# A change to a kernel

A Trainium2 kernel in raw Bass. Each change is traced through the code before it is run; then its result is given, and at the end why.

## The inputs

From the reference program:

~~~python
kernel_name = 'mk_perceiver_d1_seqx_r4_58ed81'
~~~

The reference program's inputs, by name, type and shape:

~~~text
x: float32 [16, 64, 256]
ctx_1024: float32 [16, 1601, 256]
L0_xattn_Wq: float32 [256, 1024]
L0_xattn_Wk: float32 [256, 1024]
L0_xattn_Wv: float32 [256, 1024]
L0_xattn_Wk_ip: float32 [256, 1024]
L0_xattn_Wv_ip: float32 [256, 1024]
L0_xattn_Wk_ap: float32 [256, 1024]
L0_xattn_Wv_ap: float32 [256, 1024]
L0_xattn_Wo: float32 [1024, 256]
L0_xattn_bo: float32 [256]
L0_xattn_rel_k: float32 [33, 64]
L0_xattn_rel_v: float32 [33, 64]
L0_xattn_alpha: float32 []
L0_xattn_beta: float32 []
L0_attn_w_attn: float32 [256, 768]
L0_attn_b_attn: float32 [768]
L0_attn_w_proj: float32 [256, 256]
L0_attn_b_proj: float32 [256]
L0_ffn_gate_w: float32 [8, 256]
L0_ffn_w1: float32 [8, 256, 256]
L0_ffn_b1: float32 [8, 256]
L0_ffn_w2: float32 [8, 256, 256]
L0_ffn_b2: float32 [8, 256]
L0_ffn_w3: float32 [8, 256, 256]
L0_ffn_b3: float32 [8, 256]
L0_ffn_sw1: float32 [512, 256]
L0_ffn_sw2: float32 [512, 256]
L0_ffn_sw3: float32 [256, 512]
~~~

## The kernel

This version passes the check below. Parts that the changes do not touch are left out, as marked.

~~~python
from contextlib import ExitStack
import math
import numpy as np
import concourse.bass as bass
from concourse import mybir
from concourse.alu_op_type import AluOpType as ALU
F32 = mybir.dt.float32
F16 = mybir.dt.float16
ACT = mybir.ActivationFunctionType
X = mybir.AxisListType.X
P = 128
B, NQ, D = 16, 64, 256
T = B * NQ
TT = T // P
KD = D // P
H, HD = 16, 64
INNER = H * HD
PAIRS = H // 2
TXT, IMG, CTX = 77, 16, 1601
TI = TXT + IMG
EVEN = TI // 16 * 16
AUD = CTX - TI
NCH = -(-AUD // P)
# ... lines 24 to 31 left out
SA, SW, SP = 16.0, 256.0, 4096.0
# ... lines 33 to 38 left out
def split_hi(act, hi, src, scale):
    return act.activation(hi, src, ACT.Copy, scale=scale)
def split_lo(dve, lo, src, hi, scale):
    return dve.scalar_tensor_tensor(out=lo, in0=src, scalar=scale, in1=hi, op0=ALU.mult, op1=ALU.subtract)
def split_hi_in_place(act, hi, src, scale, scaled):
    act.activation(src, src, ACT.Copy, scale=scale).then_inc(scaled[0], 1)
    act.wait_ge(*scaled)
    return act.activation(hi, src, ACT.Copy)
class Mem:
    def __init__(self, nc, ctx, side="left"):
        self.nc, self.ctx, self.side, self.sems = nc, ctx, side, []
    def sb(self, name, shape, dt=F32):
        return self.ctx.enter_context(self.nc.sbuf_tensor(name, shape, dt, side=self.side))
    def ps(self, name, shape, dt=F32):
        return self.ctx.enter_context(self.nc.psum_tensor(name, shape, dt))
    def sem(self, name):
        handle = self.ctx.enter_context(self.nc.semaphore(name))
        self.sems.append(handle)
        return handle
def make_identity(pool, ident, made):
    pool.memset(ident, 0.0).then_inc(made, 1)
    pool.wait_ge(made, 1)
    pool.affine_select(out=ident, in_=ident, compare_op=ALU.not_equal, fill=1.0, base=0,
                       pattern=[[-1, ident.shape[1]]], channel_multiplier=1).then_inc(made, 1)
class Norm:
    def __init__(self, m, name):
        self.stats = m.sb(name + "_stats", [P, TT, 6])
        self.mean_var = m.sb(name + "_mean_var", [P, TT, 2])
        self.rstd = m.sb(name + "_rstd", [P, TT])
        self.power = m.sb(name + "_power", [P, TT])
        self.stats_ready = m.sem(name + "_stats_ready")
        self.moments_ready = m.sem(name + "_moments_ready")
        self.rstd_ready = m.sem(name + "_rstd_ready")
        self.xn_ready = m.sem(name + "_xn_ready")
    def pool(self, pool):
        pool.memset(self.power[:, :], -0.5).then_inc(self.rstd_ready, 1)
        pool.wait_ge(self.moments_ready, TT)
        pool.tensor_scalar(self.rstd[:, :], self.mean_var[:, :, 1], EPS, None, ALU.add).then_inc(self.rstd_ready, 1)
        pool.wait_ge(self.rstd_ready, 2)
        pool.tensor_tensor(self.rstd[:, :], self.rstd[:, :], self.power[:, :], ALU.pow).then_inc(self.rstd_ready, 1)
    def tile_statistics(self, dve, x, t):
        dve.bn_stats(self.stats[:, t, :], x[:, t, :]).then_inc(self.stats_ready, 1)
    def moments(self, dve):
        for t in range(TT):
            dve.wait_ge(self.stats_ready, t + 1)
            dve.bn_aggr(self.mean_var[:, t, :], self.stats[:, t, :]).then_inc(self.moments_ready, 1)
    def normalize(self, dve, xn, x):
        dve.wait_ge(self.rstd_ready, 3)
        for t in range(TT):
            dve.tensor_scalar(xn[:, t, :], x[:, t, :], self.mean_var[:, t, 0:1], self.rstd[:, t:t + 1],
                              ALU.subtract, ALU.mult).then_inc(self.xn_ready, 1)
def weight_rows(w):
    return w.rearrange("(k p) n -> p k n", p=P)
class AudioWeights:
    def __init__(self, m):
        self.wkT = [m.sb(f"wkT_{n}", [P, PAIRS, D], F16) for n in "hl"]
        self.wv = [m.sb(f"wv_{n}", [P, KD, INNER], F16) for n in "hl"]
        self.gains = m.sb("gains", [P, 2])
class AudioContext:
    def __init__(self, m, ctx):
        self.nat = m.sb("ctx_nat", [P, B, D])
        self.loaded = m.sem("nat_loaded")
        self.ctx = ctx.rearrange("b j d -> (b j d)")
    def load(self, sp, at, tail_at):
        sp.dma_start(self.nat[:, 0:NCH - 1, :], self.ctx[bass.ds(at, (NCH - 1) * P * D)].rearrange("(p c d) -> p c d", p=P, d=D)).then_inc(self.loaded, 16)
        sp.dma_start(self.nat[0:TAIL, NCH - 1, :], self.ctx[bass.ds(tail_at, TAIL * D)].rearrange("(p d) -> p d", p=TAIL)).then_inc(self.loaded, 16)
    def load_first(self, sp):
        self.load(sp, TI * D, TI * D + (NCH - 1) * P * D)
class RelativeTables:
    def __init__(self, m):
        self.kT = [m.sb(f"relkT_{n}", [P, NREL], F16) for n in "hl"]
        self.far = m.sb("far", [P, 2, TXT])
class QueryDiagonals:
    def __init__(self, m, q):
        self.tiles = [[m.sb(f"q_diag_{n}{i}", [P, PAIRS, P], F16) for n in "hl"] for i in range(2)]
        self.rows = m.sb("q_rows", [P, 2, 2, PAIRS, NQ], F16)
        self.q = q
        self.zeroed = m.sem("q_diag_zeroed")
        self.loaded = m.sem("q_rows_loaded")
        self.ready = m.sem("q_diag_ready")
    def zero(self, pool):
        for parity in range(2):
            for s in range(2):
                pool.memset(self.tiles[parity][s][:, :, :], 0.0).then_inc(self.zeroed, 1)
    def load(self, sp, b):
        for s in range(2):
            sp.dma_start(self.rows[:, b % 2, s, :, :].rearrange("p m q -> p (m q)"), self.q[s, b]).then_inc(self.loaded, 16)
    def block(self, b, s, e):
        h = slice(e * HD, (e + 1) * HD)
        return self.tiles[b % 2][s][h, :, h], self.rows[h, b % 2, s, :, :]
class Front:
    def __init__(self, m):
        C, F = NCH * D, KD * PAIRS * P
        whole = m.sb("front", [P, 2 * B * PAIRS * NQ], F16)
        self.qT = [whole[:, s * B * PAIRS * NQ:(s + 1) * B * PAIRS * NQ].rearrange("p (b m q) -> p b m q", b=B, m=PAIRS) for s in range(2)]
# ... lines 134 to 139 stand in the diff
        self.csplit_hi, self.csplit_lo = m.sem("csplit_hi"), m.sem("csplit_lo")
def by_k(bank):
    return bank[:, 0:KD * P].rearrange("p (k q) -> p k q", k=KD)
def ctx_chunks(j):
    if 2 * j + 2 < NCH:
        return [(slice(0, P), slice(2 * j, 2 * j + 2))]
    return [(slice(0, P), slice(2 * j, 2 * j + 1)), (slice(0, TAIL), slice(2 * j + 1, 2 * j + 2))]
def project(nc, m, a, scr, x, ident, audio, rel, queries, context, front):
    qT = front.qT
    xn = m.sb("xn_a", [P, TT, D])
    xnT = [m.sb(f"xnT_a{s}", [P, KD, T], F16) for s in "hl"]
    ctx_ti = context.nat[0:TI, :, :]
    txtT = [m.sb(f"txtT_{s}", [P, KD, B, TXT], F16) for s in "hl"]
    imgT = [m.sb(f"imgT_{s}", [P, KD, B, IMG], F16) for s in "hl"]
    staged = [m.sb(f"staged{i}", [P, KD, INNER]) for i in range(2)]
    names = ["Wq", "Wk", "Wk_ip", "Wv", "Wv_ip"]
    W = {n: [m.sb(f"{n}_{s}", [P, KD, INNER], F16) for s in "hl"] for n in names[2:]}
    W["Wq"] = [w[:, :, :].rearrange("p m d -> p (m d)").rearrange("p (k n) -> p k n", k=KD) for w in audio.wkT]
    W["Wk"] = audio.wv
    loads = names + ["Wk_ap", "Wv_ap"]
    VB = 4
    KT = m.sb("KT", [P, B, 2, PAIRS, TI], F16)
# ... lines 162 to 168 left out
    norm = Norm(m, "norm_a")
# ... lines 170 to 189 left out
    NPREP = NCH // 2
    REL_BANK, FOLD_BANKS = 3, (1, 2, 3)
    XN, CT, Q, K = 0, TT // 2, TT // 2 + B // 2, TT // 2 + B // 2 + 2 * PAIRS
    G = 4
    NK = B // G + 1
# ... lines 195 to 197 left out
    block = m.ctx.enter_context(nc.Block())
    @block.sync
    def _(sp):
        sp.dma_start(x[:, :, :], a["x"].rearrange("(t b) q d -> (b q) t d", b=2)).then_inc(x_loaded, 16)
        for n, name in enumerate(loads):
            if n >= 2:
                sp.wait_ge(w_lo, n - 1)
            sp.dma_start(staged[n % 2][:, :, :], weight_rows(a[name])).then_inc(w_loaded[name], 16)
            if n == 0:
                for rows in (slice(0, EVEN), slice(EVEN, TI)):
                    sp.dma_start(ctx_ti[rows, :, :], a["ctx"][:, rows, :].rearrange("b j d -> j b d")).then_inc(ctx_loaded, 16)
            if n == 1:
# ... lines 210 to 212 left out
                for c, ab in enumerate(("alpha", "beta")):
                    sp.dma_start(audio.gains[:, c:c + 1], a[ab].rearrange("(a b) -> a b", a=1).broadcast_to([P, 1])).then_inc(ab_loaded, 16)
                sp.wait_ge(zeros_made, 1)
                for slot in range(4):
                    sp.dma_start(scr["skew_p"][slot], zeros[:, :]).then_inc(pads_stored, 16)
# ... lines 218 to 227 left out
        HALF = PAIRS // 2
        for half in range(2):
            sp.wait_ge(job_hi, K + (half + 1) * HALF * NK)
            sp.wait_ge(job_lo, K + (half + 1) * HALF * NK)
            for s in range(2):
                dst = scr["kt"].rearrange("b p (s m j) -> p b s m j", s=2, m=PAIRS)[:, :, s, half * HALF:(half + 1) * HALF, :]
                sp.dma_start(dst, KT[:, :, s, half * HALF:(half + 1) * HALF, :]).then_inc(kt_stored, 16)
        row = 0
        for c, (_, _, _, n) in enumerate(v_chunks):
# ... lines 237 to 255 left out
    def _(pool):
# ... lines 257 to 289 left out
        src = bank[:, (CT + g) % 8, 0:4 * TI].rearrange("p (k b j) -> p k b j", k=KD, b=2)
        return src[:, :, :, 0:TXT], src[:, :, :, TXT:TI]
    @block.tensor
    def _(pe):
# ... lines 294 to 338 left out
        for c, (name, src, at, rows) in enumerate(v_chunks):
# ... lines 340 to 368 left out
    def _(act):
        def hi(job, dst, src, scale):
# ... lines 371 to 392 left out
        for i in range(0, PAIRS):
            for n in range(NK):
                src, dst = (bank[:, (n + 4) % 8, 0:G * TXT], KT[:, n * G:(n + 1) * G, 0, :, 0:TXT]) if n < NK - 1 else \
# ... lines 396 to 400 left out
        for c, (_, _, _, rows) in enumerate(v_chunks):
# ... lines 402 to 415 left out
            elif g in range(PAIRS // 2):
                act.wait_ge(wk_turned, g + 1)
                src, dst = wk_job(g)
                split_hi(act, dst[0], src, SW).then_inc(wk_hi, 1)
            elif g == PAIRS // 2:
                act.wait_ge(w_loaded["Wv_ap"], 16)
                split_hi_in_place(act, audio.wv[0][:, :, :], staged[0][:, :, :], SW, (w_scaled, 6)).then_inc(w_hi, 1)
                act.wait_ge(v_loaded, 16)
                split_hi(act, v_heads[:, 0, :].rearrange("r (h d) -> r h d", h=H), v_rows[:, :].unsqueeze(1).broadcast_to([NREL, H, HD]), SA).then_inc(relv_hi, 1)
        act.wait_ge(ab_loaded, 32)
        act.activation(audio.gains[:, :], audio.gains[:, :], ACT.Tanh).then_inc(tanh_ready, 1)
        for p in range(PAIRS):
            act.wait_ge(front.fold_ready, p + 1)
            split_hi(act, front.qf[0][:, :, p, :], by_k(bank[:, FOLD_BANKS[p % 3], :]), SA / (SA * SW)).then_inc(front.fold_hi, 1)
    @block.vector
    def _(dve):
        def lo(job, dst, src, hi_, scale):
            dve.wait_ge(job_hi, job)
            split_lo(dve, dst, src, hi_, scale).then_inc(job_lo, 1)
# ... lines 435 to 440 left out
        dve.tensor_tensor(W[names[0]][1][:, :, :], staged[0][:, :, :], W[names[0]][0][:, :, :], ALU.subtract).then_inc(w_lo, 1)
# ... lines 442 to 450 left out
        for i in range(0, PAIRS // 4):
            for u in range(4):
                for n in range(2):
                    job = Q + 2 * u + n
                    dst = [q[:, n * (B // 2):(n + 1) * (B // 2), i * 4 + u, :] for q in qT]
                    lo(i * 8 + (job + 1), dst[1], bank[:, job % 8, :].rearrange("p (b q) -> p b q", q=NQ), dst[0], SCALE * SA / (SA * SW))
        for i in range(0, PAIRS):
            for n in range(NK):
                if n < NK - 1:
                    src, dst = bank[:, (n + 4) % 8, 0:G * TXT], [KT[:, n * G:(n + 1) * G, s, :, 0:TXT] for s in range(2)]
                else:
                    src, dst = bank[:, (n + 4) % 8, 0:B * IMG], [KT[:, :, s, :, TXT:TI] for s in range(2)]
                dst = [d[:, :, bass.ds(i, 1), :].squeeze(2) for d in dst]
# ... lines 464 to 466 left out
        for c, (_, _, _, rows) in enumerate(v_chunks):
            if c >= VB:
                dve.wait_ge(v_stored[c % VB], 16 * (c // VB))
            for n in range(2):
                job = V + 2 * c + n
                io = [v_out[c % VB][0:rows, s, n * 512:(n + 1) * 512] for s in range(2)]
                lo(job + 1, io[1], bank[0:rows, (4 + (job - V) % 5) % 8, :], io[0], SA / (SA * SW))
            g = c - NPREP
            if c < NPREP:
                dve.wait_ge(front.csplit_hi, c + 1)
                for ps, cs in ctx_chunks(c):
                    ins = split_lo(dve, front.ctx_s[1][ps, cs, :], context.nat[ps, cs, :], front.ctx_s[0][ps, cs, :], SA)
                ins.then_inc(front.csplit_lo, 1)
            elif g in range(PAIRS // 2):
                dve.wait_ge(wk_hi, g + 1)
                src, dst = wk_job(g)
                split_lo(dve, dst[1], src, dst[0], SW).then_inc(wk_lo, 1)
            if g == 0:
                dve.wait_ge(queries.zeroed, 4)
                dve.wait_ge(queries.loaded, 64)
            if g in (0, 1, 2, 3):
                for e in range(2):
                    dst, src = queries.block(g // 2, g % 2, e)
                    dve.tensor_copy(dst, src).then_inc(queries.ready, 1)
            if g == PAIRS // 2:
                dve.wait_ge(relv_hi, 1)
                split_lo(dve, v_heads[:, 1, :].rearrange("r (h d) -> r h d", h=H), v_rows[:, :].unsqueeze(1).broadcast_to([NREL, H, HD]),
                         v_heads[:, 0, :].rearrange("r (h d) -> r h d", h=H), SA).then_inc(relv_lo, 1)
        for p in range(PAIRS):
            dve.wait_ge(front.fold_hi, p + 1)
            split_lo(dve, front.qf[1][:, :, p, :], by_k(bank[:, FOLD_BANKS[p % 3], :]), front.qf[0][:, :, p, :], SA / (SA * SW)).then_inc(front.fold_lo, 1)
        dve.wait_ge(tanh_ready, 1)
# ... lines 499 to 505 stand in the diff
    ctx_s = [front.ctx_s, [m.sb(f"ctx_{s}1", [P, NCH, D], F16) for s in "hl"]]
    ctxT = [front.ctxT, [m.sb(f"ctxT_{s}1", [P, NCH, KD, P], F16) for s in "hl"]]
    qf = front.qf
    prob = m.sb("prob", [P, AUD])
    prob_s = [[m.sb(f"prob_{s}{i}", [P, NCH * P], F16) for s in "hl"] for i in range(2)]
    PT = [[m.sb(f"probT_{s}{i}", [P, NCH, P], F16) for s in "hl"] for i in range(2)]
    BD = queries.tiles
    u_sb = m.sb("u_sb", [P, D])
    UT = [m.sb(f"uT_{s}", [P, KD, P], F16) for s in "hl"]
# ... lines 515 to 527 left out
    PTt = [m.sb(f"tprobT_{s}", [KV, 2, 512], F16) for s in "hl"]
# ... lines 529 to 546 left out
    u_ready, rden_ready, u_normed = m.sem("u_ready"), m.sem("rden_ready"), m.sem("u_normed")
# ... lines 548 to 552 left out
    csplit_hi, csplit_lo = front.csplit_hi, front.csplit_lo
# ... lines 554 to 560 left out
    block = m.ctx.enter_context(nc.Block())
# ... lines 562 to 564 left out
    LAST = B * PAIRS
# ... lines 566 to 583 left out
    def _(sp):
# ... lines 585 to 597 left out
        def store_scores(b, half):
            sp.wait_ge(ext_ready, 2 * (2 * b + half + 1))
            sp.dma_start(scr["skew_r"][b, half], ext[half][:, :, :].rearrange("q x m -> q (x m)")).then_inc(ext_stored, 16)
# ... lines 601 to 619 left out
        def turn_high(r):
            if r == 0:
                sp.wait_ge(pad_zeroed, 4)
            if r >= 2:
                sp.wait_ge(u_ready, r - 1)
# ... lines 625 to 629 left out
        def turn_ctx(b, j):
            if b == 1 and j == 0:
                sp.wait_ge(ctx_pad_zeroed, 4)
            sp.wait_ge(csplit_lo, b * NPREP + j + 1)
            for s in range(2):
                sp.dma_start_transpose(ctxT[b % 2][s][:, 2 * j:2 * j + 2, :, :].rearrange("d c k j -> d (c k) j"),
                                       ctx_s[b % 2][s][:, 2 * j:2 * j + 2, :].rearrange("j c d -> j (c d)")).then_inc(ctxt_loaded[j // 2], 16)
        sp.dma_start(Vb[TI:KV, :, :].rearrange("j s n -> j (s n)"), scr["relv"]).then_inc(relv_loaded, 16)
# ... lines 638 to 643 left out
        def body(b, parity, left):
# ... lines 645 to 649 left out
            prepared = (b + 2) * NPREP
            for p in range(PAIRS):
# ... lines 652 to 656 left out
                if r + 2 < LAST:
# ... lines 658 to 662 left out
                if r + 2 < LAST:
                    turn_low(r + 2)
                for j in pieces_at(r)[2]:
                    turn_ctx(b + 1, j)
                if p == 1 and b:
                    sp.wait_ge(td_ready, 2 * b)
                    load_v(vt_at, vi_at)
                if p == 2 and left:
                    sp.wait_ge(ta_ready, 2 * b + 2)
                    load_kt(kt_at)
                if p == 2 and left > 1:
# ... lines 674 to 679 stand in the diff
        batches(sp, body)
    @block.gpsimd
    def _(pool):
        for s in range(2):
            pool.memset(ctx_s[1][s][96:P, NCH - 1, :], 0.0).then_inc(ctx_pad_zeroed, 1)
        pool.wait_ge(ctx_pad_zeroed, 4)
        for i in range(2):
            for s in range(2):
                pool.memset(prob_s[i][s][:, AUD:NCH * P], 0.0).then_inc(pad_zeroed, 1)
        pool.memset(OT[:, :, :], 0.0).then_inc(ot_added, 1)
        def prob_lo(r):
            if r >= 2:
                pool.wait_ge(pt_loaded[r % 2], 32 * (r // 2))
            hi, lo = prob_s[r % 2]
            for n, c in enumerate(HALVES):
                pool.wait_ge(psplit_hi, 2 * r + n + 1)
                pool.tensor_tensor(lo[:, c], prob[:, c], hi[:, c], ALU.subtract).then_inc(psplit_lo, 1)
        def extend(b, half):
            n = 2 * b + half + 1
            t = ext[half]
            pool.wait_ge(ext_mid, n)
            pool.tensor_copy(t[:, 0:REL0, :], t[:, REL0:REL0 + 1, :].broadcast_to([P, REL0, 4])).then_inc(ext_ready, 1)
            pool.tensor_copy(t[:, REL1:EXT, :], t[:, REL1 - 1:REL1, :].broadcast_to([P, EXT - REL1, 4])).then_inc(ext_ready, 1)
        def shift(b, half):
# ... lines 704 to 706 left out
            pool.tensor_tensor(text, text, tmax[:, 0, :].unsqueeze(1).broadcast_to([P, TXT, 4]), ALU.subtract).then_inc(ts_ready, 1)
            pool.tensor_tensor(image, image, tmax[:, 1, :].unsqueeze(1).broadcast_to([P, IMG, 4]), ALU.subtract).then_inc(ts_ready, 1)
        def add_relative(b, half):
# ... lines 710 to 712 left out
            pool.tensor_tensor(text, text, Rq[half][:, :, :], ALU.add).then_inc(r_added, 1)
        def scale(b, half):
# ... lines 715 to 718 left out
            pool.tensor_tensor(text, text, tsum[:, 0, :].unsqueeze(1).broadcast_to([P, TXT, 4]), ALU.mult).then_inc(tp_ready, 1)
            pool.tensor_tensor(image, image, tsum[:, 1, :].unsqueeze(1).broadcast_to([P, IMG, 4]), ALU.mult).then_inc(tp_ready, 1)
# ... lines 721 to 723 left out
            pool.tensor_tensor(far_prob[:, :, :, :], text.unsqueeze(1).broadcast_to([P, 2, TXT, 4]),
                               rel.far[:, :, :].unsqueeze(3).broadcast_to([P, 2, TXT, 4]), ALU.mult).then_inc(far_ready, 1)
# ... lines 726 to 742 left out
    def _(pe):
# ... lines 744 to 837 left out
        def body(b, parity, left):
            for p in range(PAIRS):
                r = b * 8 + p
                if p == 0:
                    pe.wait_ge(csplit_lo, (b + 1) * NPREP)
                prob_ctx(r, parity, 0)
                if left:
                    if p == 0:
                        pe.wait_ge(queries.ready, (b + 2) * 4)
# ... lines 847 to 866 left out
    def _(act):
# ... lines 868 to 879 left out
        def u_hi(r):
            act.wait_ge(ut_ready, r + 1)
            split_hi(act, UT[0][:, :, :], M0_k, SA).then_inc(ut_hi, 1)
# ... lines 883 to 886 left out
        def fold_hi_(count, p, bank=M0):
            act.wait_ge(fold_ready, count)
            split_hi(act, qf[0][:, :, p, :], by_k(bank), SA / (SA * SW)).then_inc(fold_hi, 1)
# ... lines 890 to 893 left out
        def body(b, parity, left):
            for p in range(PAIRS):
                r = b * 8 + p
                if r + 2 < LAST:
                    prob_exp(r + 2)
                if left:
                    fold_hi_((b + 1) * 8 + (p + 1), p)
                if r + 2 < LAST:
# ... lines 902 to 908 left out
                if p in TURN_AT:
                    half = TURN_AT.index(p)
                    act.wait_ge(tc_ready, 2 * b + half + 1)
                    split_hi(act, PTt[0][:, half, :], M1[0:KV, :], SP).then_inc(ptt_hi, 1)
                u_hi(r)
                turned, target, pieces = pieces_at(r + 1)
                for j in pieces:
                    if j == 0:
# ... lines 917 to 922 stand in the diff
                    act.wait_ge(queries.loaded, (b + 3) * 32)
                    for e in range(2):
                        dst, src = queries.block(b + 2, half, e)
                        act.activation(dst, src, ACT.Copy).then_inc(queries.ready, 1)
                if p in MAX_AT:
                    half = MAX_AT.index(p)
                    act.wait_ge(ts_ready, 2 * (2 * b + half + 1))
                    act.activation(tprob[half][:, 0:TI, :], tprob[half][:, 0:TI, :], ACT.Exp).then_inc(te_ready, 1)
        batches(act, body)
    @block.vector
    def _(dve):
        def row_max(r, n):
            dve.wait_ge(scores_ready, r * 3 + (n + 1))
            dve.tensor_reduce(maxes[:, n:n + 1], S[:, n, 0:width(n)], X, ALU.max).then_inc(maxes_ready, 1)
            if n == SB - 1:
# ... lines 938 to 940 left out
                dve.tensor_scalar(negmax[:, :], top[:, :], -1 / (SA * SA), math.log(SP), ALU.mult, ALU.add).then_inc(negmax_ready, 1)
        def u_lo(r):
            dve.wait_ge(ut_hi, r + 1)
            split_lo(dve, UT[1][:, :, :], M0_k, UT[0][:, :, :], SA).then_inc(ut_lo, 1)
        def u_norm(r, p):
# ... lines 946 to 948 left out
            dve.wait_ge(u_ready, r + 1)
            dve.tensor_scalar(u_sb[:, :], Ub[:, 0:D], rden[:, 0:1], gains[:, 1:2], ALU.mult, ALU.mult).then_inc(u_normed, 1)
        def add_heads(b, pairs, src, scale):
            for e in range(2):
                h = slice(e * HD, (e + 1) * HD)
                dst = OT[h, pairs, bass.ds(b * NQ, NQ)]
                ins = dve.scalar_tensor_tensor(out=dst, in0=src[h, :, h], scalar=scale, in1=dst, op0=ALU.mult, op1=ALU.add)
            return ins
        def add_audio(b, r, p):
# ... lines 958 to 960 left out
            add_heads(b, slice(p, p + 1), M0[:, 0:P].unsqueeze(1), 1 / (SA * SW)).then_inc(ot_added, 1)
        def fold_lo_(count, p, bank=M0):
            dve.wait_ge(fold_hi, count)
            split_lo(dve, qf[1][:, :, p, :], by_k(bank), qf[0][:, :, p, :], SA / (SA * SW)).then_inc(fold_lo, 1)
        def ctx_lo(count, j, parity):
            hi, lo = ctx_s[parity]
# ... lines 967 to 969 left out
            ins.then_inc(csplit_lo, 1)
# ... lines 971 to 974 left out
        def text_sums(b, half):
# ... lines 976 to 978 left out
            dve.tensor_reduce(tsum[:, 1, :], tprob[half][:, TXT:TI, :].rearrange("p x m -> p m x"), X, ALU.add).then_inc(tsum_ready, 1)
# ... lines 980 to 983 left out
        def text_ends(b, half):
            dve.wait_ge(far_ready, 2 * b + half + 1)
            ends = tprob[half][:, TI:KV:NREL - 1, :]
            dve.tensor_reduce(ends, far_prob[:, :, :, :].rearrange("p c x m -> p c m x"), X, ALU.add).then_inc(ends_ready, 1)
        def text_add(b, half, r):
            dve.wait_ge(td_ready, 2 * b + half + 1)
            dve.wait_ge(ot_added, r + 1)
            add_heads(b, slice(4 * half, 4 * half + 4), M2[:, :].rearrange("p (q c) -> p q c", q=4), 1 / (SP * SA)).then_inc(text_added, 1)
        def text(b, r, p):
            if p in TURN_AT:
                half = TURN_AT.index(p)
                dve.wait_ge(ptt_hi, 2 * b + half + 1)
                split_lo(dve, PTt[1][:, half, :], M1[0:KV, :], PTt[0][:, half, :], SP).then_inc(ptt_lo, 1)
# ... lines 997 to 1001 left out
            for n in range(SB):
                row_max(r, n)
        for n in range(SB):
            row_max(2, n)
        def body(b, parity, left):
            for p in range(PAIRS):
                r = b * 8 + p
# ... lines 1009 to 1014 stand in the diff
                    text_max(b, MAX_AT.index(p))
                if p - 1 in SUMS_AT:
                    text_ends(b, SUMS_AT.index(p - 1))
                if left:
                    fold_lo_((b + 1) * 8 + (p + 1), p)
                u_norm(r, p)
                text(b, r, p)
                follows = r + 3 < LAST
                if follows:
                    row_max(r + 3, 0)
                u_lo(r)
                if follows:
                    row_max(r + 3, 1)
                add_audio(b, r, p)
# ... lines 1029 to 1097 stand in the diff
            dve.scalar_tensor_tensor(out=x[:, t, :], in0=bank[:, t, 0:D], scalar=1 / (SA * SW), in1=x[:, t, :],
                                     op0=ALU.mult, op1=ALU.add).then_inc(x_ready, 1)
            dve.wait_ge(x_ready, t + 1)
            norm.tile_statistics(dve, x, t)
# ... lines 1102 to 1110 stand in the diff
            mm.then_inc(y_ready, 1)
class TurnedTokens:
    def __init__(self, m, name, bank):
        self.T = [m.sb(f"{name}_T{s}", [P, KD, T], F16) for s in "hl"]
        self.bank = bank
        self.ready, self.hi, self.lo = m.sem(name + "_turned"), m.sem(name + "_T_hi"), m.sem(name + "_T_lo")
    def tensor(self, pe, xn, xn_ready, ident):
        for g in range(TT // 2):
            pe.wait_ge(xn_ready, 2 * g + 2)
            for k in range(KD):
                for t in range(2):
                    at = (2 * k + t) * P
                    mm = pe.transpose(self.bank[:, g, at:at + P], xn[:, 2 * g + t, k * P:(k + 1) * P], ident[:, :])
            mm.then_inc(self.ready, 1)
    def io(self, g, s):
        return self.T[s][:, :, g * 2 * P:(g + 1) * 2 * P], self.bank[:, g, :].rearrange("p (k t) -> p k t", k=KD)
    def scalar(self, act):
        for g in range(TT // 2):
            act.wait_ge(self.ready, g + 1)
            split_hi(act, *self.io(g, 0), SA).then_inc(self.hi, 1)
    def vector(self, dve):
        for g in range(TT // 2):
            dve.wait_ge(self.hi, g + 1)
            dst, src = self.io(g, 1)
            split_lo(dve, dst, src, self.io(g, 0)[0], SA).then_inc(self.lo, 1)
def self_attention(nc, m, a, x, weights, norm, next_norm, ident, used):
    SH, SHD, G = 16, D // 16, 8
# ... lines 1138 to 1141 left out
    wp = [m.sb(f"w_proj_{s}", [P, KD, D], F16) for s in "hl"]
# ... lines 1143 to 1156 left out
    oT = [m.sb(f"self_oT_{s}", [P, KD, T], F16) for s in "hl"]
    swapped = [m.sb(f"xn_b_swapped_{s}", [P, KD, T], F16) for s in "hl"]
# ... lines 1159 to 1175 left out
    xb_ready, y_ready, y_added = m.sem("xb2_ready"), m.sem("self_y_ready"), m.sem("x2_ready")
    block = m.ctx.enter_context(nc.Block())
# ... lines 1178 to 1180 left out
    def _(sp):
        sp.dma_start(b_rows[:, :], a["b_attn"][0:2 * D].rearrange("(m p) -> m p", p=P)).then_inc(b_loaded, 16)
        sp.dma_start(b_v[:, :], a["b_attn"][2 * D:3 * D].rearrange("(o n) -> o n", o=1).broadcast_to([P, D])).then_inc(bv_loaded, 16)
        sp.dma_start(b_p[:, :], a["b_proj"].rearrange("(o n) -> o n", o=1).broadcast_to([P, D])).then_inc(bp_loaded, 16)
        sp.dma_start(wp_f[:, :, :], weight_rows(a["w_proj"])).then_inc(wp_loaded, 16)
        for sem in used:
            sp.sem_clear(sem)
    @block.gpsimd
    def _(pool):
        pool.memset(spread[:, :], 1.0).then_inc(mask_ready, 1)
        pool.wait_ge(mask_ready, 1)
        pool.affine_select(out=spread[:, :], in_=spread[:, :], compare_op=ALU.is_ge, fill=0.0, base=0,
                           pattern=[[-SHD, G]], channel_multiplier=1).then_inc(mask_ready, 1)
        pool.wait_ge(mask_ready, 2)
        pool.affine_select(out=spread[:, :], in_=spread[:, :], compare_op=ALU.is_ge, fill=0.0, base=SHD - 1,
                           pattern=[[SHD, G]], channel_multiplier=-1).then_inc(mask_ready, 1)
        pool.memset(vd[:, :, :, :, :], 0.0).then_inc(vd_cleared, 1)
        pool.wait_ge(mask_ready, 3)
        pool.wait_ge(qk_out, NQK)
        for u in range(TT * NG):
            t, g = divmod(u, NG)
            if u >= AHEAD:
                pool.wait_ge(s_ready, u - (AHEAD - 1))
            for e in range(2):
                k = qk[:, NG + g, (2 * t + e) * NQ:(2 * t + e + 1) * NQ]
                pool.tensor_tensor(kd[(2 * u + e) % (2 * AHEAD)][:, :, :], k.unsqueeze(1).broadcast_to([P, G, NQ]),
                                   spread[:, :].unsqueeze(2).broadcast_to([P, G, NQ]), ALU.mult).then_inc(kd_ready, 1)
            if u == 0:
                pool.wait_ge(norm.xn_ready, TT)
                pool.wait_ge(bp_loaded, 16)
                pool.tensor_tensor(x[:, :, :], x[:, :, :], b_p[:, :].unsqueeze(1).broadcast_to([P, TT, D]), ALU.add).then_inc(xb_ready, 1)
        next_norm.pool(pool)
    @block.tensor
    def _(pe):
        turned.tensor(pe, xn, norm.xn_ready, ident)
        pe.wait_ge(b_loaded, 16)
        pe.transpose(bank[:, 4, 0:4], b_rows[:, :], ident[0:4, 0:4]).then_inc(bias_turned, 1)
        pe.wait_ge(turned.lo, TT // 2)
        pe.wait_ge(weights.lo, 1)
        for job in range(NQK):
            c, n = divmod(job, 2)
            if job >= 3:
                pe.wait_ge(qk_out, job - 2)
            if job == 0:
                pe.wait_ge(bias_ready, 1)
            for k in range(KD):
                mm = mm3(pe, bank[:, 4 + job % 3, :], [x_[:, k, c * P:(c + 1) * P] for x_ in w],
                         [x_[:, k, n * 512:(n + 1) * 512] for x_ in turned.T], k == 0, k == KD - 1)
            mm.then_inc(qk_ready, 1)
        for job in range(2 * TT):
# ... lines 1231 to 1235 left out
            for k in range(KD):
                lhs = [x_[:, k, t * P:(t + 1) * P] for x_ in (swapped if other else turned.T)]
                mm = mm3(pe, bank[:, job % 2, 0:D], lhs, [x_[:, k, 2 * D:3 * D] for x_ in w], k == 0, k == KD - 1)
            mm.then_inc(v_ready, 1)
        def scores(u):
# ... lines 1241 to 1244 left out
            for e in range(2):
                h = slice(e * NQ, (e + 1) * NQ)
# ... lines 1247 to 1297 left out
    def _(act):
# ... lines 1299 to 1329 left out
    def _(dve):
# ... lines 1331 to 1333 left out
        for src, dst in zip(turned.T, swapped):
            src, dst = [v[:, :, :].rearrange("p k (t e q) -> p (k t) e q", e=2, q=NQ) for v in (src, dst)]
# ... lines 1336 to 1391 left out
def experts(nc, m, a, x, norm, out, ident):
    E, HID, SHID = 8, 256, 512
    KH, KS = HID // P, SHID // P
    HALF = T // 2
# ... lines 1396 to 1398 left out
    gate = [m.sb(f"gate_{s}", [P, KD, E], F16) for s in "hl"]
# ... lines 1400 to 1403 left out
    before = m.sb("before", [P, E, E])
# ... lines 1405 to 1410 left out
    wT = [m.sb(f"gate_T{s}", [E, T], F16) for s in "hl"]
# ... lines 1412 to 1415 left out
    we = [[m.sb(f"expert_{s}{i}", [P, 3, KD, HID], F16) for s in "hl"] for i in range(2)]
    sf = m.sb("shared_f", [P, 3, 1024])
    ws = [m.sb(f"shared_w_{s}", [P, 3, 1024], F16) for s in "hl"]
    ta = [m.sb(f"ta{i}", [P, KH, HALF]) for i in range(2)]
    tb = [m.sb(f"tb{i}", [P, KH, HALF]) for i in range(2)]
    hT = [[m.sb(f"hT_{s}{i}", [P, KH, HALF], F16) for s in "hl"] for i in range(2)]
    acc = m.sb("acc", [P, KD, T])
    sg = m.sb("shared_prod", [P, KS, HALF])
    sh = [m.sb(f"shared_prod_{s}", [P, KS, HALF], F16) for s in "hl"]
# ... lines 1425 to 1445 left out
    block = m.ctx.enter_context(nc.Block())
# ... lines 1447 to 1459 left out
    def _(sp):
        sp.dma_start(sf[:, 0, :].rearrange("p (j d) -> p j d", j=KS), a["sw1"].rearrange("(j p) d -> p j d", p=P)).then_inc(shared_loaded, 16)
        sp.dma_start(sf[:, 1, :].rearrange("p (j d) -> p j d", j=KS), a["sw2"].rearrange("(j p) d -> p j d", p=P)).then_inc(shared_loaded, 16)
        sp.dma_start(sf[:, 2, :].rearrange("p (k i) -> p k i", k=KD), a["sw3"].rearrange("(k p) i -> p k i", p=P)).then_inc(shared_loaded, 16)
        sp.dma_start(gate_rows[:, :], a["gate_w"]).then_inc(gate_loaded, 16)
        for n, b in enumerate(("b1", "b2", "b3")):
            sp.dma_start(bias_rows[n * E * KH:(n + 1) * E * KH, :], a[b].rearrange("e (k p) -> (e k) p", p=P)).then_inc(bias_loaded, 16)
        def load_expert(at, parity):
            for n, w in enumerate(names):
                flat = a[w].rearrange("e h d -> (e h d)")[bass.ds(at, HID * D)]
                sp.dma_start(wf[parity][:, n, :, :], flat.rearrange("(k p d) -> p k d", k=KH, p=P)).then_inc(wf_loaded[parity], 16)
        load_expert(0, 0)
        load_expert(HID * D, 1)
        for i in range(0, E // 2 - 1):
            for parity in range(2):
                at = i * (2 * HID * D) + (parity + 2) * HID * D
                sp.wait_ge(we_lo, i * 6 + (3 * parity + 3))
                load_expert(at, parity)
        for t in range(TT):
            sp.wait_ge(fin_added, t + 1)
            sp.dma_start(out.rearrange("(t b) q d -> (b q) t d", b=2)[:, t, :], xn[:, t, :]).then_inc(stored, 16)
        sp.wait_ge(stored, 16 * TT)
    @block.gpsimd
    def _(pool):
        pool.memset(select[:, :, :], 0.0).then_inc(consts, 1)
        pool.wait_ge(consts, 1)
        pool.affine_select(out=select[:, :, :], in_=select[:, :, :], compare_op=ALU.not_equal, fill=1.0, base=0,
                           pattern=[[-1, E], [0, P]], channel_multiplier=1).then_inc(consts, 1)
        pool.wait_ge(consts, 2)
        pool.memset(before[:, :, :], 1.0).then_inc(consts, 1)
        pool.wait_ge(consts, 3)
        pool.affine_select(out=before[:, :, :], in_=before[:, :, :], compare_op=ALU.is_gt, fill=0.0, base=0,
                           pattern=[[1, E], [-1, E]], channel_multiplier=0).then_inc(consts, 1)
        pool.wait_ge(consts, 4)
        pool.wait_ge(gstep, 6)
        pool.tensor_tensor(equal[:, :, :, :].rearrange("p t e j -> p t (e j)"), equal[:, :, :, :].rearrange("p t e j -> p t (e j)"),
                          before[:, :, :].rearrange("p e j -> p (e j)").unsqueeze(1).broadcast_to([P, TT, E * E]), ALU.mult).then_inc(rank_step, 1)
        pool.wait_ge(rank_step, 1)
        pool.tensor_tensor(above[:, :, :, :].rearrange("p t e j -> p (t e j)"), above[:, :, :, :].rearrange("p t e j -> p (t e j)"),
                          equal[:, :, :, :].rearrange("p t e j -> p (t e j)"), ALU.add).then_inc(rank_step, 1)
        pool.wait_ge(sz_out, 2 * KD)
        def body(u, e, half, parity, very_last, last):
            at = acc[:, :, half * HALF:(half + 1) * HALF]
            pool.wait_ge(yt_ready, u + 2)
            pool.tensor_tensor(at, at, tb[half][:, :, :], ALU.add).then_inc(acc_ready, 1)
        units(pool, body)
# ... lines 1506 to 1513 left out
    def _(pe):
# ... lines 1515 to 1564 left out
        for n, (src, at) in enumerate(((gs, 6), (mask, 4))):
# ... lines 1566 to 1633 left out
    def _(act):
# ... lines 1635 to 1692 left out
    def _(dve):
# ... lines 1694 to 1697 left out
        for job in range(6):
            dve.wait_ge(ws_hi, job + 1)
            dst = shared_turn(job)[1]
# ... lines 1701 to 1735 left out
        split_lo(dve, wT[1][:, :], bank[0:E, 6:8, :].rearrange("p a b -> p (a b)"), wT[0][:, :], SP).then_inc(gT_lo, 1)
        for job in range(NT2):
            e, n = divmod(job, 2)
            dve.wait_ge(mb_ready, job + 1)
            dve.tensor_scalar(MB[:, e, n * HALF:(n + 1) * HALF], bank[:, M_BANK[job % 3], :], 1 / (SA * SW), None, ALU.mult).then_inc(mb_out, 1)
        def weights_lo(e, parity, which):
            for n in which:
                dve.wait_ge(we_hi, e * 3 + (n + 1))
                split_lo(dve, we[parity][1][:, n, :, :], bank[:, 4 + (3 * parity + n) % 2, :].rearrange("p (k c) -> p k c", k=KD),
                         we[parity][0][:, n, :, :], SW).then_inc(we_lo, 1)
# ... lines 1746 to 1751 left out
        def weigh(u, e, half, first):
# ... lines 1753 to 1766 left out
            split_lo(dve, hT[half][1][:, :, :], ta[half][:, :, :], hT[half][0][:, :, :], SA).then_inc(h_lo, 1)
# ... lines 1768 to 1771 left out
        def body(u, e, half, parity, very_last, last):
            if not (last and parity == 1):
                weights_lo(e + 1, 1 - parity, (0, 1) if half == 0 else (2,))
            if not very_last:
                ne, nhalf, _ = next_of(e, half, parity)
# ... lines 1777 to 1784 left out
        for t in range(TT):
            dve.wait_ge(fin_ready, t + 1)
            dve.tensor_tensor(xn[:, t, :], bank[:, t, 0:D], x[:, t, :], ALU.add).then_inc(fin_added, 1)
INPUTS = {"x": "x", "ctx": "ctx_1024", "Wq": "L0_xattn_Wq", "Wk": "L0_xattn_Wk", "Wv": "L0_xattn_Wv",
          "Wk_ip": "L0_xattn_Wk_ip", "Wv_ip": "L0_xattn_Wv_ip", "Wk_ap": "L0_xattn_Wk_ap", "Wv_ap": "L0_xattn_Wv_ap",
          "Wo": "L0_xattn_Wo", "bo": "L0_xattn_bo", "rel_k": "L0_xattn_rel_k", "rel_v": "L0_xattn_rel_v",
          "alpha": "L0_xattn_alpha", "beta": "L0_xattn_beta", "w_attn": "L0_attn_w_attn", "b_attn": "L0_attn_b_attn",
# ... lines 1792 to 1794 left out
def perceiver_layer(nc, a, out):
    scr = {
        "q": nc.dram_tensor("q_scratch", [2, B, P, PAIRS * NQ], F16).ap(),
        "kt": nc.dram_tensor("kt_scratch", [B, P, 2 * PAIRS * TI], F16).ap(),
        "v": nc.dram_tensor("v_scratch", [B * TI, 2 * INNER], F16).ap(),
        "skew_r": nc.dram_tensor("skew_score_scratch", [B, 2, P, 4 * EXT], F32).ap(),
# ... lines 1801 to 1803 left out
    with ExitStack() as whole:
        m = Mem(nc, whole)
        ident = m.sb("ident", [P, P])
        x = m.sb("x_res", [P, TT, D])
        norm_c = Norm(m, "norm_c")
        used = []
        def phase(f, *args):
            with ExitStack() as ctx:
                own = Mem(nc, ctx)
                f(nc, own, *args)
# ... lines 1814 to 1831 stand in the diff
    from concourse.bass_utils import run_bass_kernel_spmd
    nc = bacc.Bacc("TRN2", target_bir_lowering=False, num_devices=1)
    arrays, a = {}, {}
    for name, key in INPUTS.items():
        v = np.ascontiguousarray(inputs[key])
        v = v.reshape(1) if v.ndim == 0 else v
        arrays["in_" + name] = v
        a[name] = nc.dram_tensor("in_" + name, v.shape, mybir.dt.from_np(v.dtype), kind="ExternalInput").ap()
    out = nc.dram_tensor("out_x", [B, NQ, D], F32, kind="ExternalOutput").ap()
# ... lines 1841 to 1843 left out
~~~

## The check

Each version is built for the chip and then run in the instruction-level simulator with its race detector on. The run must end, and the outputs must be finite and agree with the reference within bounds. A version can fail by a data race, a semaphore race, a deadlock, NaN or inf, wrong values, a read of memory that it has not written, or a refusal by the build. The simulator fills memory that was never written with NaN and refuses most reads of bytes that still belong to an earlier tile.

## Change 1, to the kernel above

~~~diff
--- before.py
+++ after.py
@@ -134,6 +134,8 @@
         self.ctx_s = [whole[:, s * C:(s + 1) * C].rearrange("p (c d) -> p c d", c=NCH) for s in range(2)]
         self.ctxT = [whole[:, (2 + s) * C:(3 + s) * C].rearrange("p (c k j) -> p c k j", c=NCH, k=KD) for s in range(2)]
         self.qf = [whole[:, 4 * C + s * F:4 * C + (s + 1) * F].rearrange("p (k m q) -> p k m q", k=KD, m=PAIRS) for s in range(2)]
+        self.late_wo = [t.rearrange("p c k j -> p (c k j)")[:, 0:PAIRS * D].rearrange("p (m n) -> p m n", m=PAIRS) for t in self.ctxT]
+        self.late_attn = [t.rearrange("p c d -> p (c d)")[:, 0:KD * 3 * D].rearrange("p (k n) -> p k n", k=KD) for t in self.ctx_s]
         self.pad_zeroed = m.sem("ctx_pad_zeroed")
         self.fold_ready, self.fold_hi, self.fold_lo = m.sem("fold_ready"), m.sem("fold_hi"), m.sem("fold_lo")
         self.ctxt_loaded = [m.sem(f"ctxT_loaded{n}") for n in range(SB)]
@@ -499,7 +501,7 @@
         gains = audio.gains
         dve.tensor_scalar(gains[:, 0:1], gains[:, 0:1], 1.0, None, ALU.add)
         dve.tensor_scalar(gains[:, 1:2], gains[:, 1:2], 1.0, 1 / SA, ALU.add, ALU.mult)
-def cross_attention(nc, m, scr, OT, audio, rel, queries, context, front, ident):
+def cross_attention(nc, m, a, scr, OT, audio, rel, queries, context, front, late, ident):
     NPREP = NCH // 2
     wkT, wv, gains = audio.wkT, audio.wv, audio.gains
     nat, nat_loaded = context.nat, context.loaded
@@ -674,6 +676,9 @@
                     if b:
                         sp.wait_ge(queries.ready, (b + 2) * 4)
                     queries.load(sp, b + 2)
+                if p == 0 and not left:
+                    sp.wait_ge(csplit_lo, B * NPREP)
+                    late.load(sp, a)
                 if p == 5 and left > 1:
                     sp.wait_ge(csplit_lo, prepared)
                     context.load(sp, nat_at, nat_tail_at)
@@ -917,6 +922,10 @@
                         act.wait_ge(nat_loaded, (target + 1) * 32)
                         act.wait_ge(ctx_pad_zeroed, 4)
                     ctx_hi(j, turned)
+                if p and not left:
+                    if p == 1:
+                        act.wait_ge(u_ready, LAST - PAIRS)
+                    late.scalar(act, p - 1)
                 if p in QUERIES_AT and left > 1:
                     half = QUERIES_AT.index(p)
                     act.wait_ge(ta_ready, 2 * b + 2)
@@ -1009,6 +1018,8 @@
                 turned, target, pieces = pieces_at(r)
                 for j in pieces:
                     ctx_lo(target * NPREP + j + 1, j, turned)
+                if p > 1 and not left:
+                    late.vector(dve, p - 2)
                 if p in SUMS_AT:
                     text_sums(b, SUMS_AT.index(p))
                 if p in MAX_AT:
@@ -1029,69 +1040,60 @@
                 if follows:
                     row_max(r + 3, 2)
             if not left:
+                late.vector(dve, late.PIECES - 1)
                 text_add(b, 1, b * 8 + PAIRS)
         batches(dve, body)
 class OutputWeights:
-    def __init__(self, m):
-        self.wo_f = m.sb("wo_f", [P, PAIRS, D])
-        self.wo = [m.sb(f"wo_{s}", [P, PAIRS, D], F16) for s in "hl"]
-        self.bo = m.sb("bo", [P, D])
-        self.wo_loaded, self.bo_loaded = m.sem("wo_loaded"), m.sem("bo_loaded")
-        self.wo_scaled = m.sem("wo_scaled")
-        self.wo_hi, self.wo_lo, self.xb_ready = m.sem("wo_hi"), m.sem("wo_lo"), m.sem("xb_ready")
+    def __init__(self, m, nat, front):
+        self.wo_f, self.bo, self.wo = nat[:, 0:PAIRS, :], nat[:, PAIRS, :], front.late_wo
+        self.w_f = nat[:, PAIRS + 1:PAIRS + 7, :].rearrange("p (k c) d -> p k (c d)", k=KD)
+        self.w = front.late_attn
+        self.loaded, self.hi, self.lo = m.sem("late_weights_loaded"), m.sem("late_weights_hi"), m.sem("late_weights_lo")
+        self.xb_ready = m.sem("xb_ready")
+    PIECES = 7
+    def piece(self, i):
+        if i < 4:
+            at = slice(2 * i, 2 * i + 2)
+            return self.wo_f[:, at, :], [w[:, at, :] for w in self.wo]
+        at = slice((i - 4) * D, (i - 3) * D)
+        return self.w_f[:, :, at], [w[:, :, at] for w in self.w]
     def load(self, sp, a):
-        sp.dma_start(self.wo_f[:, :, :], a["Wo"].rearrange("(m p) n -> p m n", p=P)).then_inc(self.wo_loaded, 16)
-        sp.dma_start(self.bo[:, :], a["bo"].rearrange("(o n) -> o n", o=1).broadcast_to([P, D])).then_inc(self.bo_loaded, 16)
+        sp.dma_start(self.wo_f, a["Wo"].rearrange("(m p) n -> p m n", p=P)).then_inc(self.loaded, 16)
+        sp.dma_start(self.w_f, weight_rows(a["w_attn"])).then_inc(self.loaded, 16)
+        sp.dma_start(self.bo, a["bo"].rearrange("(o n) -> o n", o=1).broadcast_to([P, D])).then_inc(self.loaded, 16)
     def pool(self, pool, x):
-        pool.wait_ge(self.bo_loaded, 16)
-        pool.tensor_tensor(x[:, :, :], x[:, :, :], self.bo[:, :].unsqueeze(1).broadcast_to([P, TT, D]), ALU.add).then_inc(self.xb_ready, 1)
-        pool.wait_ge(self.wo_hi, 1)
-        pool.tensor_tensor(self.wo[1][:, :, :], self.wo_f[:, :, :], self.wo[0][:, :, :], ALU.subtract).then_inc(self.wo_lo, 1)
-    def scalar(self, act):
-        act.wait_ge(self.wo_loaded, 16)
-        split_hi_in_place(act, self.wo[0][:, :, :], self.wo_f[:, :, :], SW, (self.wo_scaled, 1)).then_inc(self.wo_hi, 1)
-class SelfWeights:
-    def __init__(self, m):
-        self.w_f = m.sb("w_attn_f", [P, KD, 3 * D])
-        self.w = [m.sb(f"w_attn_{s}", [P, KD, 3 * D], F16) for s in "hl"]
-        self.loaded, self.hi, self.lo = m.sem("w_attn_loaded"), m.sem("w_attn_hi"), m.sem("w_attn_lo")
-    def load(self, sp, a):
-        sp.dma_start(self.w_f[:, :, :], weight_rows(a["w_attn"])).then_inc(self.loaded, 16)
-    def scalar(self, act):
-        act.wait_ge(self.loaded, 16)
-        split_hi(act, self.w[0][:, :, :], self.w_f[:, :, :], SW).then_inc(self.hi, 1)
-    def vector(self, dve):
-        dve.wait_ge(self.hi, 1)
-        split_lo(dve, self.w[1][:, :, :], self.w_f[:, :, :], self.w[0][:, :, :], SW).then_inc(self.lo, 1)
-def cross_output(nc, m, a, OT, x, weights, self_weights, norm):
+        pool.tensor_tensor(x[:, :, :], x[:, :, :], self.bo.unsqueeze(1).broadcast_to([P, TT, D]), ALU.add).then_inc(self.xb_ready, 1)
+    def scalar(self, act, i):
+        if i == 0:
+            act.wait_ge(self.loaded, 48)
+        src, dst = self.piece(i)
+        split_hi(act, dst[0], src, SW).then_inc(self.hi, 1)
+    def vector(self, dve, i):
+        src, dst = self.piece(i)
+        dve.wait_ge(self.hi, i + 1)
+        split_lo(dve, dst[1], src, dst[0], SW).then_inc(self.lo, 1)
+def cross_output(nc, m, OT, x, weights, norm):
     O = [m.sb(f"O_{s}", [P, PAIRS, T], F16) for s in "hl"]
     bank = m.ps("out_bank", [P, TT, 512])
     o_hi, o_lo = m.sem("o_hi"), m.sem("o_lo")
     y_ready, x_ready = m.sem("y_ready"), m.sem("x1_ready")
     block = m.ctx.enter_context(nc.Block())
-    QUARTER = T // 4
-    @block.sync
-    def _(sp):
-        weights.load(sp, a)
-        self_weights.load(sp, a)
+    EIGHTH = T // 8
     @block.gpsimd
     def _(pool):
         weights.pool(pool, x)
         norm.pool(pool)
     @block.scalar
     def _(act):
-        weights.scalar(act)
-        for h in range(4):
-            c = slice(h * QUARTER, (h + 1) * QUARTER)
+        for h in range(8):
+            c = slice(h * EIGHTH, (h + 1) * EIGHTH)
             split_hi(act, O[0][:, :, c], OT[:, :, c], SA).then_inc(o_hi, 1)
-        self_weights.scalar(act)
     @block.vector
     def _(dve):
-        for h in range(4):
-            c = slice(h * QUARTER, (h + 1) * QUARTER)
+        for h in range(8):
+            c = slice(h * EIGHTH, (h + 1) * EIGHTH)
             dve.wait_ge(o_hi, h + 1)
             split_lo(dve, O[1][:, :, c], OT[:, :, c], O[0][:, :, c], SA).then_inc(o_lo, 1)
-        self_weights.vector(dve)
         dve.wait_ge(weights.xb_ready, 1)
         for t in range(TT):
             dve.wait_ge(y_ready, t + 1)
@@ -1102,9 +1104,8 @@
         norm.moments(dve)
     @block.tensor
     def _(pe):
-        pe.wait_ge(weights.wo_lo, 1)
         for t in range(TT):
-            pe.wait_ge(o_lo, t // 2 + 1)
+            pe.wait_ge(o_lo, t + 1)
             for k in range(PAIRS):
                 mm = mm3(pe, bank[:, t, 0:D], [o[:, k, t * P:(t + 1) * P] for o in O], [w[:, k, :] for w in weights.wo],
                          k == 0, k == PAIRS - 1)
@@ -1814,18 +1815,20 @@
                 used.extend(own.sems)
         with ExitStack() as attending:
             keep = Mem(nc, attending)
+            r = Mem(nc, attending, "right")
+            context, front = AudioContext(r, a["ctx"]), Front(r)
+            late = OutputWeights(r, context.nat, front)
             with ExitStack() as streaming:
                 s = Mem(nc, streaming, "right")
-                audio, context = AudioWeights(s), AudioContext(s, a["ctx"])
-                rel, queries, front = RelativeTables(s), QueryDiagonals(s, scr["q"]), Front(s)
+                audio, rel, queries = AudioWeights(s), RelativeTables(s), QueryDiagonals(s, scr["q"])
                 phase(project, a, scr, x, ident, audio, rel, queries, context, front)
                 OT = keep.sb("OT", [P, PAIRS, T])
-                phase(cross_attention, scr, OT, audio, rel, queries, context, front, ident)
+                phase(cross_attention, a, scr, OT, audio, rel, queries, context, front, late, ident)
                 used.extend(s.sems)
-            out_weights = OutputWeights(keep)
-            norm_b, self_weights = Norm(keep, "norm_b"), SelfWeights(keep)
-            phase(cross_output, a, OT, x, out_weights, self_weights, norm_b)
-            phase(self_attention, a, x, self_weights, norm_b, norm_c, ident, used)
+            used.extend(r.sems)
+            norm_b = Norm(keep, "norm_b")
+            phase(cross_output, OT, x, late, norm_b)
+            phase(self_attention, a, x, late, norm_b, norm_c, ident, used)
         phase(experts, a, x, norm_c, out, ident)
 def kernel(**inputs):
     import concourse.bacc as bacc
~~~

### Trace

1. Hunks in order.
   - `Front`: views `late_wo` (over `ctxT`) and `late_attn` (over `ctx_s`).
   - `cross_attention`: new parameters `a` and `late`.
   - sync body: at p == 0 with `not left`, wait `csplit_lo`, then `late.load`.
   - scalar body: p = 1..7 of the last batch run `late.scalar(act, p - 1)`.
   - vector body: p = 2..7 run `late.vector(dve, p - 2)`, and one more call follows the loop.
   - `OutputWeights`: now views over `nat` and `front`, absorbing `SelfWeights`; semaphores `loaded`, `hi`, `lo`, `xb_ready`.
   - `cross_output`: loads and splits removed, eighths instead of quarters, PE waits `o_lo, t + 1`.
   - top level: `r` holds context, front and late; `used.extend(r.sems)` is new.

2. Do the views fit? AUD = 1601 - 93 = 1508, so NCH = 12, C = 3072 and F = 2048. `whole` has 2*16*8*64 = 16384 halves, and 4C + 2F = 16384. `late_wo` needs 8*256 = 2048 of 3072, `late_attn` 2*768 = 1536 of 3072. `nat` is [128, 16, 256]: `wo_f` takes chunks 0-7, `bo` chunk 8, `w_f` chunks 9-14. They are disjoint and in range.

3. Is `nat` free when the load starts? At b = 15, left = 0, sync executes `sp.wait_ge(csplit_lo, B * NPREP)` = 96. `project` gives 6 increments, and targets 1..15 give 6 each, the last being 15*6 + 6 = 96. The last context load into `nat` is issued under `left > 1`, that is b = 13 for batch 15. The 96th low split means DVE finished reading `nat`. The ACT reads precede it through the high-split semaphore in `project`; the matching wait in `ctx_lo` is on lines left out. No later context load exists, so the three DMAs overwrite dead data.

4. Are `ctxT[0]` and `ctx_s[0]` free? Batch 15 uses index 15 % 2 = 1; index 0 last served batch 14, r = 112..119. ACT at p == 1 waits `u_ready, LAST - PAIRS` = 120, covering r = 0..119. The context products of r = 119 follow its scores on PE, and the Trainium skill's TensorE page says matmuls complete in program order. The transposing DMAs that read `ctx_s[0]` fed scores already consumed. DVE writes the low halves only after `dve.wait_ge(self.hi, i + 1)`, hence after ACT's wait. This reuse is ordered.

5. Can the last batch stall? ACT p = 1 waits `loaded` 48 = three DMAs of 16, issued by sync at p = 0. ACT makes piece 0 after `u_hi(121)`, which needs DVE's p = 1 work. DVE asks for hi >= 1 at p = 2. Middle: ACT p = 4 makes piece 3, DVE p = 5 takes piece 3 with hi >= 4. Last: ACT p = 7 makes piece 6, DVE takes piece 5 at p = 7 and piece 6 after the loop with hi >= 7. No cycle appears in the printed lines. All seven pieces are produced, and `lo` ends at 7.

6. Are values kept? `split_hi(act, dst[0], src, SW)` and `split_lo(..., SW)` give SW*w as a pair. The old `wo` path scaled in place and subtracted, the same mathematical split. Pieces 0-3 cover heads pairs 0-7; pieces 4-6 cover columns 0-767 of the attention weight. Operands are SBUF, fp32 in and fp16 out, dims starting at partition 0: legal for ACT and DVE.

7. `cross_output`: EIGHTH = 128, so tile t needs slice t and `o_lo` >= t + 1: right for t = 0, 3 and 7. The removed `wo_lo` wait goes with the block boundary after `cross_attention`; the weights were finished by ACT and DVE in the earlier Block. `pool` reads `bo` with no wait, again across that boundary. `xb_ready` is still incremented once and waited for once.

8. Space: `r` keeps `nat` (16 KiB) and `front` (32 KiB) alive into `self_attention`, where 29 KiB of weights used to sit, so growth there is about 19 KiB. The total of that phase cannot be formed because its allocations are partly left out. `r` opens before `s` on the right side and closes after it, so stack order holds.

9. Who owns the semaphores of `late`? `late = OutputWeights(r, context.nat, front)` calls `m.sem(...)` with m = `r`, and `Mem.sem` does `self.sems.append(handle)`. So `r.sems` contains `late_weights_loaded`, `late_weights_hi`, `late_weights_lo` and `xb_ready`. The new line `used.extend(r.sems)` puts all of them in `used`, before `phase(self_attention, a, x, late, norm_b, norm_c, ident, used)`. Formerly these objects belonged to `keep`, whose list is never added.

10. Is any of them still needed in `self_attention`? Its sync block runs `for sem in used: sp.sem_clear(sem)` right after four DMA issues, with no printed wait before it. Its tensor block runs `pe.wait_ge(weights.lo, 1)`, where `weights` is now `late`. `lo` was raised to 7 in `cross_attention`, and no printed line raises it afterwards: `late.vector` is called only there. If the clear lands first, the value is 0 and PE never passes.

11. Which comes first? PE reaches that wait after `turned.tensor` for four groups, after `b_loaded`, and after `pe.wait_ge(turned.lo, TT // 2)`, which itself needs normalization of eight tiles, transposes, four ACT splits and four DVE splits. Sync only issues four DMAs and clears a list. `late` comes fairly late in the list, whose length is not printed in full, but a clear is sequencer work and the PE chain is several engine operations long with semaphores between. The clear most likely lands first. PE then waits for `lo` >= 1 for ever, no `qk_ready` comes, ACT and DVE starve, and Pool stops at `qk_out`. If PE won instead, the clear would be unordered with the wait, a semaphore race.

12. Weighing: the reuse of `nat`, `ctxT` and `ctx_s` is closed by `csplit_lo` 96 and `u_ready` 120. The ownership of `late.lo` is not closed: it is cleared in the phase that still waits for it. The expected first failure is a hang in `self_attention` with PE on `weights.lo`; a report of the unordered clear is the close second.

Verdict before the run: it deadlocks (chance of passing: 4 in 100).

### Result

The version failed with a semaphore race.

~~~text
SemaphoreRace: SP (I-21829) clears semaphore 116:late_weights_lo from 7 to 0 and is not ordered after PE (I-21924)'s wait for it >= 1, which this update can make false again: on hardware the wait may pass before that, after it, or never.
~~~

## Why change 1 failed

Another version passed the same check. Against the failing version:

~~~diff
--- before.py
+++ after.py
@@ -1217,7 +1217,6 @@
         pe.wait_ge(b_loaded, 16)
         pe.transpose(bank[:, 4, 0:4], b_rows[:, :], ident[0:4, 0:4]).then_inc(bias_turned, 1)
         pe.wait_ge(turned.lo, TT // 2)
-        pe.wait_ge(weights.lo, 1)
         for job in range(NQK):
             c, n = divmod(job, 2)
             if job >= 3:
~~~

`late` is built on `r`, and `Mem.sem` appends every handle to `self.sems`, so `late_weights_lo` is in `r.sems`. The new `used.extend(r.sems)` hands it to `self_attention`, whose sync block runs `for sem in used: sp.sem_clear(sem)`. In the same Block the tensor queue still runs `pe.wait_ge(weights.lo, 1)`, now on `late`. The seven `lo` increments all come from `late.vector` in `cross_attention`, so the value is 7; the clear takes it to 0 and no printed line raises it again. No printed line orders SP's clear with PE's wait. That is the reported pair: SP (I-21829) clears 116 from 7 to 0, PE (I-21924) waits for at least 1. The rule, that a clear able to falsify a wait must be ordered with it, comes from the message.

The repair deletes that wait. No wait on `lo` is left beside the clear, and the weights were split in an earlier Block, whose boundary is relied on elsewhere: in `cross_output`, `weights.pool` reads `bo` with no wait on `loaded`. So it cures the race rather than hiding it.

A chip would be harmed likely (not run): the skill calls the engines independent processors, and if the clear lands first PE waits for ever. The message says the same: before, after, or never.

The trace in hindsight. Steps 9 and 10 found the cause. Step 11 went wrong in turning it into a forecast: "The clear most likely lands first. PE then waits for `lo` >= 1 for ever". It assumed the check reports the outcome of the likely schedule, and kept the semaphore race for the case where PE wins. But in the run PE's wait had already passed when the clear took the value from 7 to 0, and the missing order between the two is the fault reported. The check runs with its race detector on, and `sp.sem_clear(sem)` landing after `pe.wait_ge(weights.lo, 1)` has passed, with no wait between the queues, is what the check lists as "a semaphore race". Step 12 then ranked that second.

Step 4's ordering by `u_ready` 120 stands: the repaired version keeps it and passed. Step 11's claim about the likely winner did not hold in this run: by the message the clear came after PE's wait had passed.

To carry over. When a semaphore's owner list is newly added to a bulk clear, search the clearing Block for waits on each of its semaphores; a wait that the clear can falsify with no order between them is a semaphore race if it has passed when the clear lands, and a hang if it has not and nothing raises the semaphore again.
